# A change to a kernel

A Trainium2 kernel in raw Bass. Each change is traced through the code before it is run; then its result is given, and at the end why.

## The inputs

From the reference program:

~~~python
kernel_name = 'mk_seq_preln_d1_jaxref_r8_da3bb0'
~~~

The reference program's inputs, by name, type and shape:

~~~text
L0_attn_x: float32 [8, 512, 128]
L0_attn_Wq: float32 [128, 128]
L0_attn_bq: float32 [128]
L0_attn_Wk: float32 [128, 128]
L0_attn_bk: float32 [128]
L0_attn_Wv: float32 [128, 128]
L0_attn_bv: float32 [128]
L0_attn_Wo: float32 [128, 128]
L0_attn_bo: float32 [128]
L0_ffn_Wg_s: float32 [256, 128]
L0_ffn_Wu_s: float32 [256, 128]
L0_ffn_Wd_s: float32 [128, 256]
L0_ffn_Wg: float32 [8, 256, 128]
L0_ffn_Wu: float32 [8, 256, 128]
L0_ffn_Wd: float32 [8, 128, 256]
L0_ffn_Wr: float32 [8, 128]
L0_ffn_rb: float32 [8]
~~~

## The kernel

This version passes the check below. Parts that the changes do not touch are left out, as marked.

~~~python
from contextlib import ExitStack
import numpy as np
import concourse.bass as bass
from concourse import mybir
ALU = mybir.AluOpType
ACT = mybir.ActivationFunctionType
AX = mybir.AxisListType
F32 = mybir.dt.float32
F16 = mybir.dt.float16
U32 = mybir.dt.uint32
I32 = mybir.dt.int32
P = 128
ROWS, SEQ, DM = 8, 512, 128
HEADS, DK = 16, 8
GROUPS, PER = 4, 4
TT = SEQ // P
EXP, HID, CH = 9, 256, 2
ROUTED = EXP - 1
# ... lines 19 to 33 left out
XSCALE, WSCALE = 256.0, 64.0
# ... lines 35 to 39 left out
TO_WHOLE = 1.5 * 2.0 ** 23
SLOTS = 2 * GROUPS * TT
UNITS = SLOTS // 2
RING = 4
LAG = 4
LAST_SUMS = {0: 14, 2: 15}
TAIL = ROWS * SLOTS
TAIL_SUMS = {0: 14, 1: 15}
S_XT1, S_COPYX1, S_Q, S_SCALEQ, S_K, S_SCALEK, S_V = 1, 2, 3, 4, 8, 9, 11
S_QHI, S_QLO, S_KHI, S_KLO, S_PLACEV, S_KNEG = 5, 6, 10, 12, 13, 13
S_STOREQ, S_LOADQ, S_STOREK, S_LOADK = 7, 12, 14, 20
S_STATS1, S_AGGR1, S_POW1, S_APPLY1, S_ADDBO = 27, 28, 28, 29, 31
# ... lines 52 to 57 stand in the diff
PLACE_AT = {1: 2, 3: 3, 9: 4, 11: 5, 17: 6, 19: 7}
FIRST_SHIFT = 2
PREP_FIRST, PREP_EVERY = 12, 4
ROUTE_GROUPS = [(0, 1), (2, 3), (4, 5), (6,)]
DENSE = 7
GROUP_OF = {j: g for g, rows in enumerate(ROUTE_GROUPS) for j in rows}
# ... lines 64 to 70 stand in the diff
    return MAXN - TT * len(ROUTE_GROUPS[g]) + TT * ROUTE_GROUPS[g].index(j) + t
def scatter_slot(g, k):
    return SLOTS * (ROUTE_GROUPS[g][-1] + 1) + S_SCATTER + k
SCATTERS = [2 * TT * len(rows) for rows in ROUTE_GROUPS]
SHARED, SPARSE, FULL = "shared", "sparse", "full"
def plan():
    shared = [(SLOTS * (j + 1) + S_COPYX2 + 3, (SHARED, j, t, None)) for j in range(ROWS - 1) for t in range(TT)]
    sparse = [(scatter_slot(g, SCATTERS[g]) + 8, (SPARSE, g, i, None)) for g in range(len(ROUTE_GROUPS)) for i in range(GTILES[g])]
    tiles, slots = [], []
    for a in range(SLOTS + 1, TAIL, 2):
        queue = sparse if sparse and sparse[0][0] <= a else shared
        if queue and queue[0][0] <= a:
            tiles.append(queue.pop(0)[1])
            slots.append(a)
    late = [tile for _, tile in shared]
    dense = [(SHARED, DENSE, t, None) for t in range(TT)] + [(FULL, DENSE, t, e) for t in range(TT) for e in range(ROUTED)]
# ... lines 87 to 93 stand in the diff
        elif a >= TAIL + E_TILES and dense and other:
            tiles.append(dense.pop(0))
            slots.append(a)
        elif ready:
            tiles.append(sparse.pop(0)[1])
            slots.append(a)
        a += 1
    return tiles, slots
TILES, GU_SLOT = plan()
# ... lines 103 to 110 left out
HID_SLOT = GU_SLOT
ROUTED_TILES = [i for i, tile in enumerate(TILES) if tile[0] == SPARSE]
RANK = {i: r for r, i in enumerate(ROUTED_TILES)}
D_MAIN = sum(a < TAIL + 2 for a in D_SLOT)
GU_MAIN = sum(a < TAIL + 2 for a in GU_SLOT)
LAST_TILE = {}
for _i, _tile in enumerate(TILES):
    LAST_TILE[_tile[:2]] = _i
END = D_SLOT[-1] + 1
# ... lines 120 to 160 stand in the diff
Y_ACT = [i for i in ROUTED_TILES if D_SLOT[i] >= TAIL + 2]
READ_DVE = [i for i in range(NT) if i not in Y_ACT]
def at(slots):
    found = {}
    for i, a in enumerate(slots):
        found.setdefault(a, []).append(i)
    return found
GU_AT, D_AT, HID_AT, LO_AT = at(GU_SLOT), at(D_SLOT), at(HID_SLOT), at(LO_SLOT)
ROWS_AT, Y_AT = at(ROW_SLOT), at(Y_SLOT)
BATCH_AT = at([GU_SLOT[TILES.index((SPARSE, g, first, None))] - 1 for g, first, _ in BATCHES])
TURNED = 6
for _j in range(ROWS - TURNED):
    assert GU_SLOT[LAST_TILE[SHARED, _j]] < SLOTS * (_j + TURNED + 1) + S_XT2
# ... lines 174 to 182 stand in the diff
    return sum(len(rows) for rows in ROUTE_GROUPS[:g]) + row + 1
# ... lines 184 to 189 stand in the diff
            return ctx.enter_context(nc.sbuf_tensor(name, shape, dt))
        def ps(name, shape):
            return ctx.enter_context(nc.psum_tensor(name, shape, F32))
        def sem(name):
            return ctx.enter_context(nc.semaphore(name))
        def sems(name, n):
            return [sem(f"{name}{i}") for i in range(n)]
        def dram(name, shape, dt):
            return nc.dram_tensor(name, shape, dt, kind="Internal").ap()
        score = [ps(f"score{i}", [P, 2, SEQ]) for i in range(2)]
        o_ps, g_ps, d_ps, r_ps = (ps(n, [P, SEQ]) for n in ("o_ps", "g_ps", "d_ps", "r_ps"))
# ... lines 201 to 222 left out
        q_parts, k_parts, k_minus = (sb(n, [P, 2, SEQ], F16) for n in ("q_parts", "k_parts", "k_minus"))
        o_t = sb("o_t", [P, SEQ])
        x_pack = [sb(f"x_pack{i}", [P, TT, 2 * DM], F16) for i in range(4)]
        x2_t = [sb(f"x2_t{i}", [P, 2 * SEQ], F16) for i in range(TURNED)]
        first_q, first_k = (x2_t[i][:, :].rearrange("p (h t) -> p h t", h=2) for i in range(2))
        put_q_hi, put_q_lo, put_k_hi, put_k_lo = (
# ... lines 229 to 241 stand in the diff
        prob, rest = sb("prob", [P, TT, PAD]), sb("rest", [P, TT, PAD])
        top8, wanted = sb("top8", [P, TT, 8]), sb("wanted", [P, TT, 8])
        mask = [sb(f"mask{i}", [P, MAXN + 1, ROUTED], F16) for i in range(2)]
        weight = [sb(f"weight{i}", [P, MAXN, ROUTED]) for i in range(2)]
        place = [[sb(f"place{i}{c}", [P, MAXN], U32) for c in "ab"] for i in range(len(ROUTE_GROUPS))]
        share = [[sb(f"share{i}{c}", [P, MAXN]) for c in "ab"] for i in range(len(ROUTE_GROUPS))]
        expert = [sb(f"expert{i}", [P, MAXT], I32) for i in range(len(ROUTE_GROUPS))]
        spread, whole = sb("spread", [P, ROUTED]), sb("whole", [P, ROUTED])
        scan = [sb(f"scan{i}", [P, 2 * ROUTED]) for i in range(4)]
        before = sb("before", [P, ROUTED])
        pos, chosen = sb("pos", [P, MAXN, ROUTED]), sb("chosen", [P, MAXN, ROUTED])
        far, both = sb("far", [P, MAXN]), sb("both", [P, MAXN])
# ... lines 254 to 263 stand in the diff
        magic_step, magic_rows, bias_ready = sem("magic_step"), sem("magic_rows"), sem("bias_ready")
        staged, w_hi_ready, w_split = sems("staged", 2), sem("w_hi_ready"), sem("w_split")
        stats_done, mv_done, var_ready, rstd_ready = (
            sems(n, 2) for n in ("stats_done", "mv_done", "var_ready", "rstd_ready"))
        xn_ready, xs_ready, x_hi_ready, pack_ready = (sem(n) for n in ("xn_ready", "xs_ready", "x_hi_ready", "pack_ready"))
        res_ready = sem("res_ready")
        xt1_done, xt_ready = sem("xt1_done"), sem("xt_ready")
        q_done, k_done, v_done = sem("q_done"), sem("k_done"), sem("v_done")
        qf_ready, kf_ready, v_ready = sem("qf_ready"), sem("kf_ready"), sem("v_ready")
        q_hi_ready, k_hi_ready = sem("q_hi_ready"), sem("k_hi_ready")
        q_split, k_split, k_negated = sem("q_split"), sem("k_split"), sem("k_negated")
        q_stored, k_stored = sem("q_stored"), sem("k_stored")
        puts_clear, puts_ready, put_done = sem("puts_clear"), sem("puts_ready"), sem("put_done")
        q_placed, k_placed, q_loaded, k_loaded = sem("q_placed"), sem("k_placed"), sem("q_loaded"), sem("k_loaded")
        scored, sined, summed = sem("scored"), sem("sined"), sem("summed")
        o_ready, y_done, x1_done = sem("o_ready"), sem("y_done"), sem("x1_done")
        xt2_done, x2t_ready = sem("xt2_done"), sem("x2t_ready")
        r_done, logit_ready, tanh_ready = sem("r_done"), sem("logit_ready"), sem("tanh_ready")
# ... lines 282 to 288 stand in the diff
        half_summed, combined, out_stored = sem("half_summed"), sem("combined"), sem("out_stored")
        def x_row(b):
            return x_all[:, b * TT * DM:(b + 1) * TT * DM]
        def x_tile(b, t):
            return x_all[:, (b * TT + t) * DM:(b * TT + t + 1) * DM]
# ... lines 294 to 300 left out
        def wait_hi(engine, i):
            if i in HI_ACT:
                engine.wait_ge(hi_by_act, HI_ACT.index(i) + 1)
            else:
                engine.wait_ge(hi_by_dve, HI_DVE.index(i) + 1)
        def wait_lo(engine, i):
            if i in LO_DVE:
                engine.wait_ge(lo_by_dve, LO_DVE.index(i) + 1)
            else:
                engine.wait_ge(lo_by_pool, LO_POOL.index(i) + 1)
        def wait_read(engine, i):
            if i in Y_ACT:
# ... lines 313 to 324 stand in the diff
            out_rows = out.rearrange("b (t p) d -> p b t d", p=P)
            def load_x(b, loaded):
# ... lines 327 to 334 left out
            def store_q(n):
                sync.wait_ge(q_split, n + 1)
                hi, lo = (q_parts[:, i:i + 1, :] for i in range(2))
                sync.dma_start(q_four[:, 0:2], hi.broadcast_to([P, 2, SEQ])).then_inc(q_stored, 16)
                sync.dma_start(q_four[:, 2:4], lo.broadcast_to([P, 2, SEQ])).then_inc(q_stored, 16)
                sync.dma_start(q_three[:, 0:2], hi.broadcast_to([P, 2, SEQ])).then_inc(q_stored, 16)
                sync.dma_start(q_three[:, 2:3], lo).then_inc(q_stored, 16)
            def load_heads(tile, three, four, pairs, loaded):
                for i in range(2):
                    for row, n, store in ((0, 3, three), (32, 4, four)):
                        heads = store.rearrange("(j i d) g t -> i (d g) j t", j=PAIRS, i=2)
                        row += 64 * i
                        sync.dma_start(tile[row:row + DK * n, pairs, :], heads[i][:, pairs, :]).then_inc(loaded, 16)
# ... lines 348 to 352 left out
            def load_keys(n):
                sync.wait_ge(k_stored, 64 * n)
                load_heads(keys[n % 2], k_three, k_four, slice(0, PAIRS), k_loaded)
            def stage_weights(e):
                if e >= 2:
                    sync.wait_ge(w_split, e - 1)
                mine = stage[e % 2]
# ... lines 360 to 383 stand in the diff
            def store_last(t):
                wait_read(sync, TILES.index((FULL, DENSE, t, ROUTED - 1)))
                sync.dma_start(out_rows[:, DENSE, t], x_tile(DENSE, t)).then_inc(out_stored, 16)
# ... lines 387 to 394 left out
            for a in range(END + 1):
                b, s = divmod(a, SLOTS)
# ... lines 397 to 404 stand in the diff
                    stage_weights((a - PREP_FIRST + 6) // 2)
                if a in (SLOTS + 16, SLOTS + 18):
                    clear((a - SLOTS - 16) // 2)
# ... lines 408 to 427 left out
            for i in range(YR):
                sync.wait_ge(y_stored[i], 16 * len(range(i, len(ROUTED_TILES), YR)))
        @block.tensor
        def _(pe):
            def xt1(n):
# ... lines 433 to 439 left out
                for t in range(TT):
                    mm = pe.transpose(r_ps[:, t * P:(t + 1) * P], xn[:, t, :], id_s[:, :])
# ... lines 442 to 451 left out
            def project_v(n, bank):
                if n:
                    pe.wait_ge(kf_ready, n + 1)
                for t in range(TT):
                    mm = pe.matmul(bank[:, t * P:(t + 1) * P], xn_t[:, t * P:(t + 1) * P], wv_s[:, :],
                                   start=True, stop=True)
                mm.then_inc(v_done, 1)
            def scores(b, u):
# ... lines 460 to 470 left out
                for i in range(2):
                    rows = slice(64 * i, 64 * i + 64)
                    mm = pe.matmul(score[h][:, i, :], keys[b % 2][rows, 2 * j + h, kt * P:(kt + 1) * P],
                                   queries[b % 2][rows, 2 * j + h, :], start=True, stop=True)
                mm.then_inc(scored, 1)
            def sum_values(b, k):
                j, kt = k // TT, k % TT
                pe.wait_ge(sined, b * SLOTS + 2 * k + 2)
                if k == 0:
                    pe.wait_ge(v_ready, b + 1)
                    if b:
                        pe.wait_ge(o_ready, b)
                for i in range(PER):
                    h = (j * PER + i) * 32
                    mm = pe.matmul(o_ps[32 * i:32 * i + 32, :], vals[b % 2][:, kt, h:h + 32], attn[k % RING][:, i, :],
                                   start=(k == 0), stop=(k == UNITS - 1))
                mm.then_inc(summed, 1)
            def project_out(j):
# ... lines 489 to 491 left out
                else:
                    pe.wait_ge(logit_ready, j)
                    pe.wait_ge(pos_ready, sum(rows[-1] <= j - 1 for rows in ROUTE_GROUPS))
                for t in range(TT):
                    mm = pe.matmul(r_ps[:, t * P:(t + 1) * P], o_t[:, t * P:(t + 1) * P], wo_s[:, :],
                                   start=True, stop=True)
# ... lines 498 to 503 stand in the diff
                    pe.wait_ge(v_ready, j + 3)
                turned_rows = r_ps[:, :].bitcast(F16)
                for half in range(2):
                    for t in range(TT):
                        mm = pe.transpose(turned_rows[:, half * SEQ + t * P:half * SEQ + (t + 1) * P],
                                          x_pack[j % 4][:, t, half * DM:(half + 1) * DM], id16[:, :])
                mm.then_inc(xt2_done, 1)
            def route(j):
                pe.wait_ge(x2t_ready, j + 1)
                x_t = x2_t[j % TURNED]
                for t in range(TT):
                    here = r_ps[:, t * ROUTED:(t + 1) * ROUTED]
                    hi, lo = (x_t[:, half * SEQ + t * P:half * SEQ + (t + 1) * P] for half in range(2))
# ... lines 517 to 519 left out
                    mm = pe.matmul(here, lo, wr_lo[:, :], start=False, stop=True)
                mm.then_inc(r_done, 1)
            def ranks(g):
                last = ROUTE_GROUPS[g][-1]
                t0 = token_tile(g, ROUTE_GROUPS[g][0], 0)
                picked = mask[g % 2]
                pe.wait_ge(mask_ready, last + 1)
                pe.wait_ge(logit_ready, last + 1)
                pe.matmul(r_ps[:, t0 * ROUTED:(MAXN + 1) * ROUTED], upper[:, :],
                          picked[:, t0:MAXN + 1, :].rearrange("p t e -> p (t e)"), start=True, stop=False, skip_group_check=True)
                for t in range(t0, MAXN):
                    later = MAXN - t
                    mm = pe.matmul(r_ps[:, (t + 1) * ROUTED:(MAXN + 1) * ROUTED].rearrange("p (t e) -> p t e", e=ROUTED), ones[:, :],
# ... lines 533 to 538 stand in the diff
                _, found = nc.values_load_multi_w_load_instructions(
                    expert[g][0:1, first:end], engines=[mybir.EngineType.PE], min_val=0, max_val=(ROUTED - 1) * P,
                    skip_runtime_bounds_check_because="tile_experts clamps the table")
                for k, value in enumerate(found):
                    place_of[g, first + k] = value
            def piece(i, part):
                kind, row, t, e = TILES[i]
                if kind == SPARSE:
                    return part[:, :, :].rearrange("p e n -> p (e n)")[:, bass.ds(place_of[row, t], P)]
                return part[:, own(e + 1 if kind == FULL else 0), :]
# ... lines 549 to 557 stand in the diff
                pe.wait_ge(w_split, 1 if kind == SHARED else EXP)
                if i >= GU_MAIN + BANKS - 1:
                    pe.wait_ge(hid_ready, i - BANKS + 1)
# ... lines 561 to 563 left out
                for c in range(2 * CH):
                    here = bank[:, c * P:(c + 1) * P]
# ... lines 566 to 568 left out
                    mm = pe.matmul(here, lo_part, hi, start=False, stop=True)
                mm.then_inc(gu_done, 1)
            def down(i):
# ... lines 572 to 576 left out
                here = d_bank(i)
                for c in range(CH):
                    hi, lo = (half[i % HB][:, c * P:(c + 1) * P] for half in (hid_hi, hid_lo))
# ... lines 580 to 582 left out
                    mm = pe.matmul(here, hi, lo_part, start=False, stop=(c == CH - 1))
# ... lines 584 to 607 left out
            for a in range(END + 1):
# ... lines 609 to 640 left out
                if 1 <= b < ROWS:
                    if s == S_OUT:
                        project_out(b - 1)
                    if s == S_XT2:
                        xt2(b - 1)
                    if s == S_ROUTE:
# ... lines 647 to 652 stand in the diff
                    xt2(ROWS - 1)
                if tail == E_ROUTE:
                    route(ROWS - 1)
        @block.scalar
        def _(act):
            def copy_xt(n):
# ... lines 659 to 661 left out
                act.activation(xn_t[:, :], r_ps[:, :], ACT.Copy).then_inc(xt_ready, 1)
            def scale_q(n, bank):
# ... lines 664 to 666 left out
                act.activation(qf[:, :], bank, ACT.Identity, bias=bqs[:, 0:1], scale=float(QSCALE)).then_inc(qf_ready, 1)
# ... lines 668 to 672 left out
            def sine(b, u):
                k = u // 2
                act.wait_ge(scored, b * SLOTS + u + 1)
# ... lines 676 to 756 left out
        def _(dve):
            def norm_stats(n, which):
                for t in range(TT):
                    ins = dve.bn_stats(stats[which][:, t, :], x_tile(n, t))
                ins.then_inc(stats_done[which], 1)
            def norm_aggr(n, which):
                dve.wait_ge(stats_done[which], n + 1)
                for t in range(TT):
                    ins = dve.bn_aggr(mv[which][:, t, :], stats[which][:, t, :])
# ... lines 766 to 771 left out
            def norm_first(n, tiles):
# ... lines 773 to 775 left out
                for t in tiles:
                    ins = dve.tensor_scalar(xn[:, t, :], x_tile(n, t), mv[0][:, t, 0:1], rstd[0][:, t:t + 1], ALU.subtract, ALU.mult)
                ins.then_inc(xn_ready, 1)
            def norm_second(n, tiles):
                dve.wait_ge(rstd_ready[1], n + 1)
                for t in tiles:
                    ins = dve.tensor_scalar(xs[:, t, :], x_tile(n, t), mv[1][:, t, 0:1], rstd[1][:, t:t + 1], ALU.subtract, ALU.mult)
                ins.then_inc(xs_ready, 1)
            def place_v(n, bank):
                dve.wait_ge(v_done, n + 1)
                for t in range(TT):
                    src = bank[:, t * P:(t + 1) * P].rearrange("p (a j d) -> p a j d", a=PER, j=GROUPS)
                    bias = bv_s[:, :].rearrange("p (a j d) -> p a j d", a=PER, j=GROUPS)
                    base = vals[n % 2][:, t, :]
                    dst = bass.AP(base.tensor, base.offset, [base.ap[0], [32, PER], [PER * 32 + DK, GROUPS], [1, DK]])
                    ins = dve.tensor_tensor(dst, src, bias, ALU.add)
# ... lines 792 to 831 left out
            def split_weights(e):
                dve.wait_ge(w_hi_ready, e + 1)
                for k in range(PIECES):
                    ins = dve.scalar_tensor_tensor(out=w_lo[k][:, own(e), :], in0=stage[e % 2][:, k * P:(k + 1) * P], scalar=WSCALE,
# ... lines 836 to 850 left out
            def pack_lo(j):
                dve.wait_ge(x_hi_ready, j + 1)
                mine = x_pack[j % 4]
# ... lines 854 to 859 left out
            def top_two(j):
                step = 4 * j
# ... lines 862 to 864 left out
                for t in range(TT):
                    ins = dve.max(top8[:, t, :], prob[:, t, 0:ROUTED])
# ... lines 867 to 869 left out
            def choose(j):
                g = GROUP_OF.get(j, len(ROUTE_GROUPS))
                t0 = token_tile(g, j, 0) if j in GROUP_OF else 0
                step = 4 * j
                dve.wait_ge(top_step, step + 3)
                for t in range(TT):
                    ins = dve.match_replace(rest[:, t, :], wanted[:, t, :], prob[:, t, :], -2.0)
# ... lines 877 to 884 left out
            def parts(g):
                t0 = token_tile(g, ROUTE_GROUPS[g][0], 0)
                tiles, n = slice(t0, MAXN), MAXN - t0
# ... lines 888 to 902 left out
            def places(g):
                tiles = slice(token_tile(g, ROUTE_GROUPS[g][0], 0), MAXN)
# ... lines 905 to 909 left out
                dve.tensor_reduce(both[:, tiles], chosen[:, tiles, :], AX.X, ALU.add).then_inc(place_step, 1)
# ... lines 911 to 913 left out
                dve.tensor_scalar(place[g][1][:, tiles], far[:, tiles], -1.0, None, ALU.add).then_inc(places_ready, 1)
            def tile_experts(g):
                nt = GTILES[g]
                ends = scan[3][0:1, ROUTED:].unsqueeze(1).broadcast_to([1, nt, ROUTED])
                dve.tensor_tensor(started[0:1, 0:nt, :], ends, tile_no[0:1, 0:nt].unsqueeze(2).broadcast_to([1, nt, ROUTED]), ALU.is_le).then_inc(place_step, 1)
                settle(g, 10)
                dve.tensor_reduce(passed[0:1, 0:nt], started[0:1, 0:nt, :], AX.X, ALU.add).then_inc(place_step, 1)
                settle(g, 11)
                dve.tensor_scalar(expert[g][0:1, 0:nt], passed[0:1, 0:nt], float(ROUTED - 1), float(P), ALU.min, ALU.mult).then_inc(experts_ready, 1)
            def shares(g):
                t0 = token_tile(g, ROUTE_GROUPS[g][0], 0)
                tiles, n = slice(t0, MAXN), MAXN - t0
                w = weight[g % 2][:, tiles, :]
                dve.tensor_tensor(is_far[:, tiles, :], chosen[:, tiles, :], far[:, tiles].unsqueeze(2).broadcast_to([P, n, ROUTED]), ALU.is_equal).then_inc(place_step, 1)
                settle(g, 12)
                dve.tensor_tensor(far_w[:, tiles, :], is_far[:, tiles, :], w, ALU.mult).then_inc(place_step, 1)
                settle(g, 13)
                dve.tensor_tensor(near_w[:, tiles, :], w, far_w[:, tiles, :], ALU.subtract).then_inc(shares_ready, 1)
# ... lines 932 to 937 stand in the diff
                    wait_lo(dve, i - HR)
                dve.scalar_tensor_tensor(out=hid[i % HR][:, :], in0=gu_bank(i)[:, HID:2 * HID], scalar=UNSCALE * HSCALE, in1=gate[i % 2][:, :],
                                         op0=ALU.mult, op1=ALU.mult).then_inc(hid_ready, 1)
                if i in HI_ACT:
                    return
                dve.wait_ge(hid_ready, i + 1)
                if i >= HB:
                    dve.wait_ge(down_done, i - HB + 1)
                dve.tensor_copy(hid_hi[i % HB][:, :], hid[i % HR][:, :]).then_inc(hi_by_dve, 1)
            def hidden_lo(i):
                wait_hi(dve, i)
                dve.tensor_tensor(hid_lo[i % HB][:, :], hid[i % HR][:, :], hid_hi[i % HB][:, :], ALU.subtract).then_inc(lo_by_dve, 1)
            def read_down(i):
                kind, row, t, e = TILES[i]
                dve.wait_ge(down_done, i + 1)
                here = d_bank(i)
                if kind == SPARSE:
                    r = RANK[i]
                    if r >= YR:
                        dve.wait_ge(y_stored[r % YR], 16 * (r // YR))
                    dve.tensor_copy(y_sb[r % YR][:, :], here).then_inc(d_read, 1)
                    return
                if kind == FULL:
                    dve.wait_ge(weight_ready, ROWS)
                    wait_read(dve, TILES.index((FULL, row, t, e - 1) if e else (SHARED, row, t, None)))
                    scale = weight[len(ROUTE_GROUPS) % 2][:, t, e:e + 1]
                else:
                    dve.wait_ge(x1_done, row + 1)
                    scale = DOWN_UNSCALE
                dve.scalar_tensor_tensor(out=x_tile(row, t), in0=here, scalar=scale, in1=x_tile(row, t), op0=ALU.mult, op1=ALU.add).then_inc(d_read, 1)
# ... lines 968 to 981 stand in the diff
                dve.memset(matrix.rearrange("p j m -> p (j m)").bitcast(F32), 0.0).then_inc(puts_clear, 1)
            dve.wait_ge(ld_x0, 16)
# ... lines 984 to 986 left out
            dve.tensor_tensor(magic_sum[:, :], id_s[:, SUM_ROW:SUM_ROW + 1], id_s[:, 64 + SUM_ROW:64 + SUM_ROW + 1], ALU.add)
            dve.tensor_tensor(magic_back[:, :], id_s[:, BACK_ROW:BACK_ROW + 1], id_s[:, 64 + BACK_ROW:64 + BACK_ROW + 1], ALU.add).then_inc(magic_step, 1)
# ... lines 989 to 991 left out
            dve.tensor_scalar(two_back[:, :], magic_back[:, :], TWO_BACK_K, None, ALU.mult).then_inc(magic_step, 1)
# ... lines 993 to 997 left out
            dve.scalar_tensor_tensor(out=magic[:, :], in0=magic_sum[:, :], scalar=TWO_MAGIC_K, in1=two_back[:, :],
                                     op0=ALU.mult, op1=ALU.subtract).then_inc(magic_step, 1)
# ... lines 1000 to 1018 left out
            for a in range(END + 1):
# ... lines 1020 to 1065 left out
                if 1 <= b < ROWS:
                    j = b - 1
                    last = j in GROUP_OF and ROUTE_GROUPS[GROUP_OF[j]][-1] == j
# ... lines 1069 to 1104 left out
                if tail == E_LOGIT:
                    logits(ROWS - 1)
                if tail == E_TOP:
# ... lines 1108 to 1113 stand in the diff
                for g, row in combines_at(a):
                    combine(g, row, 0)
                for g, row in combines_at(a - 1):
                    combine(g, row, 1)
        @block.gpsimd
        def _(pool):
            def inv_sqrt(n, which):
                pool.wait_ge(var_ready[which], n + 1)
                pool.tensor_tensor(rstd[which][:, :], var_eps[which][:, :], minus_half[:, :], ALU.pow).then_inc(rstd_ready[which], 1)
            def add_bo(n):
                pool.wait_ge(xn_ready, 2 * n + 2)
                row = x_row(n).rearrange("p (t d) -> p t d", t=TT)
                pool.tensor_tensor(row, row, bo_s[:, :].unsqueeze(1).broadcast_to([P, TT, DM]), ALU.add).then_inc(res_ready, 1)
            def weights_hi(e):
                pool.wait_ge(staged[e % 2], 32 * (e // 2 + 1))
                for k in range(PIECES):
                    ins = pool.tensor_scalar(w_hi[k][:, own(e), :], stage[e % 2][:, k * P:(k + 1) * P], WSCALE, 1.0, ALU.mult, ALU.mult)
                ins.then_inc(w_hi_ready, 1)
            def hidden_lo(i):
                wait_hi(pool, i)
                pool.tensor_tensor(hid_lo[i % HB][:, :], hid[i % HR][:, :], hid_hi[i % HB][:, :], ALU.subtract).then_inc(lo_by_pool, 1)
            def scatter(g, row, t, c):
                j = ROUTE_GROUPS[g][row]
                tile = token_tile(g, j, t)
                if (row, t, c) == (0, 0, 0):
                    pool.wait_ge(places_ready, g + 1)
# ... lines 1140 to 1155 stand in the diff
            pool.wait_ge(consts, 1)
            inv_sqrt(0, 0)
            pool.wait_ge(xn_ready, 2)
# ... lines 1159 to 1161 left out
                pool.memset(mask[i][:, :, :], 0.0)
            for k in range(4):
                pool.memset(scan[k][:, :], 0.0)
# ... lines 1165 to 1170 stand in the diff
            pool.tensor_scalar(upper[:, :], lane[:, :], 0.0, 1.0, ALU.is_gt, ALU.mult)
            pool.wait_ge(ld_id, 16)
            pool.tensor_scalar(id16[:, :], id_s[:, :], 1.0, 1.0, ALU.mult, ALU.mult).then_inc(consts, 1)
            pool.wait_ge(ld_r, 16)
            pool.tensor_scalar(wr64[:, :], wr_s[:, :], WSCALE, 1.0, ALU.mult, ALU.mult).then_inc(table_step, 1)
            pool.wait_ge(table_step, 1)
            pool.tensor_scalar(wr_hi[:, :], wr64[:, :], 1.0, 1.0, ALU.mult, ALU.mult).then_inc(table_step, 1)
            pool.wait_ge(table_step, 2)
            pool.tensor_tensor(wr_lo[:, :], wr64[:, :], wr_hi[:, :], ALU.subtract).then_inc(consts, 1)
# ... lines 1180 to 1182 left out
            for a in range(END + 1):
# ... lines 1184 to 1196 left out
                e = prep_at(a)
                if e is not None:
# ... lines 1199 to 1206 stand in the diff
    from concourse.bass_utils import run_bass_kernel_spmd as _run
    order = np.arange(DM).reshape(PER, GROUPS, DK).transpose(1, 0, 2).reshape(-1)
# ... lines 1209 to 1227 left out
~~~

## The check

Each version is built for the chip and then run in the instruction-level simulator with its race detector on. The run must end, and the outputs must be finite and agree with the reference within bounds. A version can fail by a data race, a semaphore race, a deadlock, NaN or inf, wrong values, a read of memory that it has not written, or a refusal by the build. The simulator fills memory that was never written with NaN and refuses most reads of bytes that still belong to an earlier tile.

## Change 1, to the kernel above

~~~diff
--- before.py
+++ after.py
@@ -52,6 +52,8 @@
 S_COPYO, S_OUT, S_RES, S_STATS2, S_AGGR2, S_POW2, S_APPLY2, S_XHI, S_XLO = 3, 6, 7, 8, 9, 9, 11, 14, 15
 S_XT2, S_COPYX2, S_ROUTE, S_LOGIT, S_TANH, S_TOP, S_CHOOSE = 16, 17, 19, 20, 20, 21, 22
 S_PREFIX, S_DISPATCH, S_SCATTER = 23, 24, 27
+S_WHERE, S_LANES, S_VALUES, S_OWN, S_OWNERS = 1, (2, 4), 5, 14, 15
+E_WHERE, E_LANES, E_VALUES, E_OWN, E_OWNERS = 0, (1, 2), 4, 7, 8
 E_COPYO, E_OUT, E_RES, E_POW2, E_APPLY2, E_XHI, E_XLO = 1, 3, 3, 4, 5, 7, 8
 E_XT2, E_COPYX2, E_ROUTE, E_LOGIT, E_TANH, E_TOP, E_CHOOSE = 10, 10, 12, 12, 12, 13, 14
 E_TILES = 13
@@ -64,7 +66,7 @@
 GTILES = [2 * TT * len(rows) + ROUTED - 1 for rows in ROUTE_GROUPS]
 MAXT = max(GTILES)
 MAXN = TT * max(len(rows) for rows in ROUTE_GROUPS)
-XT, HR, HB, YR = 5, 5, 8, 6
+XT, HR, HB, YR = 3, 5, 8, 6
 BATCH = 6
 BANKS = 3
 def token_tile(g, j, t):
@@ -87,7 +89,7 @@
     a = TAIL
     while sparse or late or dense:
         ready = sparse and sparse[0][0] <= a
-        other = not ready or (a - TAIL) % 3 == 0
+        other = not ready or (a - TAIL) % 2 == 0
         if late and other:
             tiles.append(late.pop(0))
             slots.append(a)
@@ -120,41 +122,29 @@
 def batches():
     return [(g, a, min(a + BATCH, GTILES[g])) for g in range(len(ROUTE_GROUPS)) for a in range(0, GTILES[g], BATCH)]
 BATCHES = batches()
+LOADS = [range(RANK[TILES.index((SPARSE, g, k, None))], RANK[TILES.index((SPARSE, g, min(k + 1, GTILES[g] - 1), None))] + 1)
+         for g in range(len(ROUTE_GROUPS)) for k in range(0, GTILES[g], 2)]
+LOAD_OF = {r: n for n, ranks in enumerate(LOADS) for r in ranks}
 def row_slots():
     out = []
-    for r, i in enumerate(ROUTED_TILES):
-        g = TILES[i][1]
+    for n, ranks in enumerate(LOADS):
+        g = TILES[ROUTED_TILES[ranks[0]]][1]
         a = scatter_slot(g, SCATTERS[g]) + 1
-        if r >= XT:
-            a = max(a, GU_SLOT[ROUTED_TILES[r - XT]] + 1)
+        if n >= XT:
+            a = max(a, GU_SLOT[ROUTED_TILES[LOADS[n - XT][-1]]] + 1)
         out.append(max(a, out[-1]) if out else a)
     return out
 ROW_SLOT = row_slots()
 Y_SLOT = [D_SLOT[i] + 1 for i in ROUTED_TILES]
 LAST_RANK = [RANK[LAST_TILE[SPARSE, g]] for g in range(len(ROUTE_GROUPS))]
-def gather_slots():
-    taken = {scatter_slot(g, k) for g in range(len(ROUTE_GROUPS)) for k in range(SCATTERS[g])}
-    out = []
-    for g in range(len(ROUTE_GROUPS)):
-        a, mine = Y_SLOT[LAST_RANK[g]] + 6, []
-        while len(mine) < SCATTERS[g]:
-            if a not in taken:
-                mine.append(a)
-                taken.add(a)
-            a += 1
-        out.append(mine)
-    return out
-GATHER_SLOT = gather_slots()
-GATHERS_BEFORE = [sum(SCATTERS[:g]) for g in range(len(ROUTE_GROUPS))]
+def back_slot(g, row):
+    return Y_SLOT[LAST_RANK[g]] + 6 + row
 def combine_slot(g, row):
-    last = GATHER_SLOT[g][2 * TT * (row + 1) - 1]
-    if g == len(ROUTE_GROUPS) - 1:
-        return last + 6
-    return max(last + 8, TAIL + 16) if last + 8 >= TAIL else last + 8
+    a = back_slot(g, 0) + 4 + 3 * row
+    return max(a, TAIL + 16 + row) if a >= TAIL else a
 END = max(END, combine_slot(len(ROUTE_GROUPS) - 1, 0) + 3)
 HI_ACT = [i for i, a in enumerate(HID_SLOT) if a >= TAIL + 2]
-_gathering = {a for slots in GATHER_SLOT for a in slots}
-LO_DVE = [i for i in HI_ACT if HID_SLOT[i] + 1 in _gathering or GATHER_SLOT[-1][-1] <= HID_SLOT[i] <= GATHER_SLOT[-1][-1] + 3]
+LO_DVE = [i for i in HI_ACT if TILES[i][0] == SPARSE]
 HI_DVE = [i for i in range(NT) if i not in HI_ACT]
 LO_POOL = [i for i in range(NT) if i not in LO_DVE]
 LO_SLOT = [a + 1 if i in HI_ACT else a for i, a in enumerate(HID_SLOT)]
@@ -174,9 +164,8 @@
 def scatters_at(a):
     return [(g, k // (2 * TT), k // 2 % TT, k % 2) for g in range(len(ROUTE_GROUPS))
             for k in [a - scatter_slot(g, 0)] if 0 <= k < SCATTERS[g]]
-def gathers_at(a):
-    return [(g, k // (2 * TT), k // 2 % TT, k % 2) for g in range(len(ROUTE_GROUPS))
-            for k, slot in enumerate(GATHER_SLOT[g]) if slot == a]
+def backs_at(a):
+    return [(g, row) for g, rows in enumerate(ROUTE_GROUPS) for row in range(len(rows)) if back_slot(g, row) == a]
 def combines_at(a):
     return [(g, row) for g, rows in enumerate(ROUTE_GROUPS) for row in range(len(rows)) if combine_slot(g, row) == a]
 def combined_rows(g, row):
@@ -184,6 +173,14 @@
 def prep_at(a):
     e, off = divmod(a - PREP_FIRST, PREP_EVERY)
     return e if 0 <= e < EXP and off == 0 else None
+def owners_at(a, in_rows, in_tail):
+    b, s = divmod(a, SLOTS)
+    for g, rows in enumerate(ROUTE_GROUPS):
+        if b == rows[-1] + 2 and s == (in_rows if b < ROWS else in_tail):
+            return g
+    return None
+def owned_before(b):
+    return sum(rows[-1] + 2 <= b for rows in ROUTE_GROUPS)
 def sine_attention_moe_kernel(nc, x, wq, bq, wk, bk, wv, bv, wo, bo, wgu, wd, wr, rb, ident, out):
     with ExitStack() as ctx:
         def sb(name, shape, dt=F32):
@@ -229,13 +226,13 @@
             x_pack[i][:, :, :].rearrange("p t n -> p (t n)").rearrange("p (j m) -> p j m", j=PAIRS) for i in range(4))
         q_rest, k_rest = sb("q_rest", [P, 1]), sb("k_rest", [P, 1])
         w_hi, w_lo = ([sb(f"{n}{k}", [P, EXP, P], F16) for k in range(PIECES)] for n in ("w_hi", "w_lo"))
-        xt = [sb(f"xt{i}", [P, 2, P], F16) for i in range(XT)]
+        xt = [sb(f"xt{i}", [P, 2, 2 * P], F16) for i in range(XT)]
         gate = [sb(f"gate{i}", [P, HID]) for i in range(2)]
         hid = [sb(f"hid{i}", [P, HID]) for i in range(HR)]
         hid_hi = [sb(f"hid_hi{i}", [P, HID], F16) for i in range(HB)]
         hid_lo = [sb(f"hid_lo{i}", [P, HID], F16) for i in range(HB)]
         y_sb = [sb(f"y_sb{i}", [P, DM]) for i in range(YR)]
-        y_back = sb("y_back", [P, MAXN * 2 + SCATTERS[-1], DM])
+        y_back = sb("y_back", [P, MAXN * 2, DM])
         stage = [y_back[:, :, :].rearrange("p t n -> p (t n)")[:, i * WCOLS:(i + 1) * WCOLS] for i in range(2)]
         zeros = sb("zeros", [P, 2 * DM], F16)
         logit, tanh_z = sb("logit", [P, TT, ROUTED]), sb("tanh_z", [P, TT, ROUTED])
@@ -254,10 +251,14 @@
         is_far, far_w, near_w = (sb(n, [P, MAXN, ROUTED]) for n in ("is_far", "far_w", "near_w"))
         tile_no, started, passed = sb("tile_no", [P, MAXT]), sb("started", [P, MAXT, ROUTED]), sb("passed", [P, MAXT])
         lane = sb("lane", [P, P])
+        sorted_to, tile_raw, tile_of, lane_of = (sb(n, [P, MAXN, 2]) for n in ("sorted_to", "tile_raw", "tile_of", "lane_of"))
+        lane_no, home = sb("lane_no", [P, P]), sb("home", [P, MAXN, 2])
+        in_lane, home_in = sb("in_lane", [P, MAXN, 2, P], F16), sb("home_in", [P, MAXN, 2, MAXT], F16)
+        owner = [sb(f"owner{i}", [P, MAXT], U32) for i in range(len(ROUTE_GROUPS))]
         q_three, k_three = (dram(n, (P, 3, SEQ), F16) for n in ("q_three", "k_three"))
         q_four, k_four = (dram(n, (P, 4, SEQ), F16) for n in ("q_four", "k_four"))
         x_sorted = [dram(f"x_sorted{i}", (MAXT * P, 2 * DM), F16) for i in range(2)]
-        y_sorted = [dram(f"y_sorted{i}", (MAXT * P, DM), F32) for i in range(2)]
+        y_home = [dram(f"y_home{i}", (1 + 2 * MAXN * P, DM), F32) for i in range(len(ROUTE_GROUPS))]
         ld_x0, ld_x1, ld_x, ld_id, ld_qk, ld_wv, ld_small, ld_wo, ld_r = (
             sem(n) for n in ("ld_x0", "ld_x1", "ld_x", "ld_id", "ld_qk", "ld_wv", "ld_small", "ld_wo", "ld_r"))
         zeroed, lanes, consts, table_step = sem("zeroed"), sem("lanes"), sem("consts"), sem("table_step")
@@ -282,7 +283,9 @@
         top_step, mask_ready, weight_ready = sem("top_step"), sem("mask_ready"), sem("weight_ready")
         ranked, pos_ready, place_step, places_ready, experts_ready, shares_ready = (
             sem(n) for n in ("ranked", "pos_ready", "place_step", "places_ready", "experts_ready", "shares_ready"))
-        cleared, scattered, gathered = sem("cleared"), sem("scattered"), sems("gathered", 3)
+        where_step, tiles_found, lanes_found, lanes_ready, in_tile_ready, home_ready, own_done, owners_ready = (
+            sem(n) for n in ("where_step", "tiles_found", "lanes_found", "lanes_ready", "in_tile_ready", "home_ready", "own_done", "owners_ready"))
+        cleared, scattered, gathered = sem("cleared"), sem("scattered"), sems("gathered", 2)
         xt_loaded, y_stored = sems("xt_loaded", XT), sems("y_stored", YR)
         gu_done, gate_ready, hid_ready, hi_by_dve, hi_by_act, lo_by_pool, lo_by_dve, down_done, d_read, y_copied = (
             sem(n) for n in ("gu_done", "gate_ready", "hid_ready", "hi_by_dve", "hi_by_act", "lo_by_pool", "lo_by_dve", "down_done", "d_read", "y_copied"))
@@ -313,12 +316,8 @@
                 engine.wait_ge(y_copied, Y_ACT.index(i) + 1)
             else:
                 engine.wait_ge(d_read, READ_DVE.index(i) + 1)
-        def back_rows(g, row):
-            return 2 * MAXN if g == len(ROUTE_GROUPS) - 1 else row * 2 * TT
-        def gathers_of(g, row):
-            return gathered[2 if g == len(ROUTE_GROUPS) - 1 else row]
         def scattered_by(g):
-            return 16 * (GATHERS_BEFORE[g] + SCATTERS[g])
+            return 16 * sum(SCATTERS[:g + 1])
         @block.sync
         def _(sync):
             x_tiles = x.rearrange("b (t p) d -> p b t d", p=P)
@@ -360,24 +359,27 @@
                 sync.dma_start(mine[:, 0:2 * HID], wgu[e]).then_inc(staged[e % 2], 16)
                 sync.dma_start(mine[:, 2 * HID:].rearrange("p (c n) -> p c n", c=CH),
                                wd[e].rearrange("(c p) n -> p c n", p=P)).then_inc(staged[e % 2], 16)
-            def load_rows(r):
-                _, g, tile, _ = TILES[ROUTED_TILES[r]]
+            def load_rows(n):
+                ranks = LOADS[n]
+                _, g, tile, _ = TILES[ROUTED_TILES[ranks[0]]]
                 sync.wait_ge(scattered, scattered_by(g))
-                if r >= XT:
-                    sync.wait_ge(gu_done, ROUTED_TILES[r - XT] + 1)
-                sync.dma_start_transpose(xt[r % XT][:, :, :], x_sorted[g % 2][tile * P:(tile + 1) * P, :]).then_inc(xt_loaded[r % XT], 16)
+                if n >= XT:
+                    sync.wait_ge(gu_done, ROUTED_TILES[LOADS[n - XT][-1]] + 1)
+                sync.dma_start_transpose(xt[n % XT][:, :, 0:len(ranks) * P],
+                                         x_sorted[g % 2][tile * P:(tile + len(ranks)) * P, :]).then_inc(xt_loaded[n % XT], 16)
             def clear(i):
                 sync.wait_ge(zeroed, 1)
                 sync.dma_start(x_sorted[i].rearrange("(t p) n -> p t n", p=P),
                                zeros[:, :].unsqueeze(1).broadcast_to([P, MAXT, 2 * DM])).then_inc(cleared, 16)
-            def store_y(r):
-                i = ROUTED_TILES[r]
-                _, g, tile, _ = TILES[i]
-                if tile == 0 and g >= 2:
-                    for row in range(len(ROUTE_GROUPS[g - 2])):
-                        sync.wait_ge(gathered[row], 16 * 2 * TT * (g - 1))
-                wait_read(sync, i)
-                sync.dma_start(y_sorted[g % 2][tile * P:(tile + 1) * P, :], y_sb[r % YR][:, :]).then_inc(y_stored[r % YR], 16)
+            def load_back(g, row):
+                if row == 0:
+                    for i in range(YR):
+                        sync.wait_ge(y_stored[i], 16 * len(range(i, LAST_RANK[g] + 1, YR)))
+                if g:
+                    sync.wait_ge(combined, combined_rows(g - 1, row))
+                first = 1 + token_tile(g, ROUTE_GROUPS[g][row], 0) * 2 * P
+                sync.dma_start(y_back[:, row * 2 * TT:(row + 1) * 2 * TT, :],
+                               y_home[g][first:first + 2 * TT * P, :].rearrange("(k p) n -> p k n", p=P)).then_inc(gathered[row], 16)
             def store_row(j, count):
                 sync.wait_ge(combined, count)
                 sync.dma_start(out_rows[:, j], x_row(j).rearrange("p (t d) -> p t d", t=TT)).then_inc(out_stored, 16)
@@ -397,8 +399,8 @@
                 ahead = s - FIRST_SHIFT if b == 0 else s
                 for r in ROWS_AT.get(a, ()):
                     load_rows(r)
-                for r in Y_AT.get(a, ()):
-                    store_y(r)
+                for g, row in backs_at(a):
+                    load_back(g, row)
                 if s == 2 and b + 2 < ROWS:
                     load_x(b + 2, ld_x)
                 if a in (PREP_FIRST - 6, PREP_FIRST - 4):
@@ -498,6 +500,8 @@
                 mm.then_inc(y_done, 1)
             def xt2(j):
                 pe.wait_ge(pack_ready, j + 1)
+                if owned_before(j + 1):
+                    pe.wait_ge(owners_ready, owned_before(j + 1))
                 if j == 0:
                     pe.wait_ge(consts, 3)
                 if j + 2 < ROWS:
@@ -533,6 +537,16 @@
                                    picked[:, t:t + 1, :].broadcast_to([P, later, ROUTED]),
                                    start=False, stop=(later == 1), skip_group_check=True)
                 mm.then_inc(ranked, 1)
+            def own_places(g, b):
+                pe.wait_ge(lanes_ready, 2 * g + 2)
+                pe.wait_ge(home_ready, g + 1)
+                pe.wait_ge(v_ready, min(b + 2, ROWS))
+                pe.wait_ge(x1_done, b)
+                pairs = [(q, c) for q in range(token_tile(g, ROUTE_GROUPS[g][0], 0), MAXN) for c in range(2)]
+                for q, c in pairs:
+                    mm = pe.matmul(r_ps[:, 0:GTILES[g]], in_lane[:, q, c, :], home_in[:, q, c, 0:GTILES[g]],
+                                   start=((q, c) == pairs[0]), stop=((q, c) == pairs[-1]))
+                mm.then_inc(own_done, 1)
             place_of = {}
             def look_up(g, first, end):
                 pe.wait_ge(experts_ready, g + 1)
@@ -549,9 +563,10 @@
             def gate_up(i):
                 kind, row, t, e = TILES[i]
                 if kind == SPARSE:
-                    r = RANK[i]
-                    pe.wait_ge(xt_loaded[r % XT], 16 * (r // XT + 1))
-                    hi, lo = xt[r % XT][:, 0, :], xt[r % XT][:, 1, :]
+                    n = LOAD_OF[RANK[i]]
+                    first = (RANK[i] - LOADS[n][0]) * P
+                    pe.wait_ge(xt_loaded[n % XT], 16 * (n // XT + 1))
+                    hi, lo = (xt[n % XT][:, half, first:first + P] for half in range(2))
                 else:
                     pe.wait_ge(x2t_ready, row + 1)
                     hi, lo = (x2_t[row % TURNED][:, half * SEQ + t * P:half * SEQ + (t + 1) * P] for half in range(2))
@@ -647,6 +662,9 @@
                         route(b - 1)
                     if s == S_PREFIX and b - 1 in GROUP_OF and ROUTE_GROUPS[GROUP_OF[b - 1]][-1] == b - 1:
                         ranks(GROUP_OF[b - 1])
+                g = owners_at(a, S_OWN, E_OWN)
+                if g is not None:
+                    own_places(g, b)
                 if tail == E_OUT:
                     project_out(ROWS - 1)
                 if tail == E_XT2:
@@ -932,6 +950,46 @@
                 dve.tensor_reduce(share[g][1][:, tiles], far_w[:, tiles, :], AX.X, ALU.add)
                 dve.wait_ge(shares_ready, 2 * g + 1)
                 dve.tensor_reduce(share[g][0][:, tiles], near_w[:, tiles, :], AX.X, ALU.add).then_inc(shares_ready, 1)
+            def where(g):
+                tiles = slice(token_tile(g, ROUTE_GROUPS[g][0], 0), MAXN)
+                step = 3 * g
+                dve.wait_ge(places_ready, g + 1)
+                if g:
+                    dve.wait_ge(lanes_ready, 2 * g)
+                    dve.wait_ge(home_ready, g)
+                dve.scalar_tensor_tensor(out=sorted_to[:, tiles, 0], in0=both[:, tiles], scalar=-1.0, in1=far[:, tiles], op0=ALU.add, op1=ALU.subtract)
+                dve.tensor_scalar(sorted_to[:, tiles, 1], far[:, tiles], -1.0, None, ALU.add).then_inc(where_step, 1)
+                dve.wait_ge(where_step, step + 1)
+                dve.tensor_scalar(tile_raw[:, tiles, :], sorted_to[:, tiles, :], -63.5, 1.0 / P, ALU.add, ALU.mult).then_inc(where_step, 1)
+                dve.wait_ge(where_step, step + 2)
+                dve.tensor_scalar(tile_raw[:, tiles, :], tile_raw[:, tiles, :], TO_WHOLE, None, ALU.add).then_inc(where_step, 1)
+                dve.wait_ge(where_step, step + 3)
+                dve.tensor_scalar(tile_of[:, tiles, :], tile_raw[:, tiles, :], TO_WHOLE, None, ALU.subtract).then_inc(tiles_found, 1)
+                dve.wait_ge(tiles_found, g + 1)
+                dve.scalar_tensor_tensor(out=lane_of[:, tiles, :], in0=tile_of[:, tiles, :], scalar=-float(P), in1=sorted_to[:, tiles, :],
+                                         op0=ALU.mult, op1=ALU.add).then_inc(lanes_found, 1)
+            def mark_lanes(g, c):
+                t0 = token_tile(g, ROUTE_GROUPS[g][0], 0)
+                n = MAXN - t0
+                dve.wait_ge(lanes_found, g + 1)
+                if g:
+                    dve.wait_ge(own_done, g)
+                dve.tensor_tensor(in_lane[:, t0:MAXN, c, :], lane_no[:, :].unsqueeze(1).broadcast_to([P, n, P]),
+                                  lane_of[:, t0:MAXN, c].unsqueeze(2).broadcast_to([P, n, P]), ALU.is_equal).then_inc(lanes_ready, 1)
+            def mark_homes(g):
+                t0 = token_tile(g, ROUTE_GROUPS[g][0], 0)
+                n, nt = 2 * (MAXN - t0), GTILES[g]
+                here, mine = (part[:, t0:MAXN, :].rearrange("p q c -> p (q c)") for part in (tile_of, home))
+                if g:
+                    dve.wait_ge(own_done, g)
+                marks = home_in[:, t0:MAXN, :, 0:nt].rearrange("p q c i -> p (q c) i")
+                dve.tensor_tensor(marks, tile_no[:, 0:nt].unsqueeze(1).broadcast_to([P, n, nt]),
+                                  here.unsqueeze(2).broadcast_to([P, n, nt]), ALU.is_equal).then_inc(in_tile_ready, 1)
+                dve.wait_ge(in_tile_ready, g + 1)
+                dve.tensor_tensor(marks, marks, mine.unsqueeze(2).broadcast_to([P, n, nt]), ALU.mult).then_inc(home_ready, 1)
+            def owners(g):
+                dve.wait_ge(own_done, g + 1)
+                dve.tensor_scalar(owner[g][:, 0:GTILES[g]], r_ps[:, 0:GTILES[g]], 0.0, None, ALU.add).then_inc(owners_ready, 1)
             def hidden(i):
                 dve.wait_ge(gate_ready, i + 1)
                 if i >= HR:
@@ -968,14 +1026,14 @@
             def combine(g, row, c):
                 j = ROUTE_GROUPS[g][row]
                 if c == 0:
-                    dve.wait_ge(gathers_of(g, row), 16 * 2 * TT * (1 if g == len(ROUTE_GROUPS) - 1 else g + 1))
+                    dve.wait_ge(gathered[row], 16 * (g + 1))
                     wait_read(dve, LAST_TILE[SHARED, j])
                     dve.wait_ge(shares_ready, 2 * g + 2)
                 else:
                     dve.wait_ge(half_summed, combined_rows(g, row))
                 for t in range(TT):
                     tile = token_tile(g, j, t)
-                    ins = dve.scalar_tensor_tensor(out=x_tile(j, t), in0=y_back[:, back_rows(g, row) + 2 * t + c, :], scalar=share[g][c][:, tile:tile + 1],
+                    ins = dve.scalar_tensor_tensor(out=x_tile(j, t), in0=y_back[:, row * 2 * TT + 2 * t + c, :], scalar=share[g][c][:, tile:tile + 1],
                                                    in1=x_tile(j, t), op0=ALU.mult, op1=ALU.add)
                 ins.then_inc(combined if c else half_summed, 1)
             for matrix in (put_k_hi, put_k_lo, put_q_hi, put_q_lo):
@@ -1108,6 +1166,14 @@
                     top_two(ROWS - 1)
                 if tail == E_CHOOSE:
                     choose(ROWS - 1)
+                for step, in_rows, in_tail in ((where, S_WHERE, E_WHERE), (mark_homes, S_VALUES, E_VALUES), (owners, S_OWNERS, E_OWNERS)):
+                    g = owners_at(a, in_rows, in_tail)
+                    if g is not None:
+                        step(g)
+                for c in range(2):
+                    g = owners_at(a, S_LANES[c], E_LANES[c])
+                    if g is not None:
+                        mark_lanes(g, c)
                 e = prep_at(a - 1)
                 if e is not None:
                     split_weights(e)
@@ -1140,16 +1206,14 @@
                     pool.wait_ge(cleared, 32)
                 pool.indirect_dma_start(out=x_sorted[g % 2], out_offset=bass.IndirectOffsetOnAxis(ap=place[g][c][:, tile:tile + 1], axis=0),
                                         in_=x_pack[j % 4][:, t, :], in_offset=None).then_inc(scattered, 16)
-            def gather(g, row, t, c):
-                j = ROUTE_GROUPS[g][row]
-                tile = token_tile(g, j, t)
-                if (row, t, c) == (0, 0, 0):
-                    for i in range(YR):
-                        pool.wait_ge(y_stored[i], 16 * len(range(i, LAST_RANK[g] + 1, YR)))
-                    if 0 < g < len(ROUTE_GROUPS) - 1:
-                        pool.wait_ge(combined, combined_rows(g - 1, len(ROUTE_GROUPS[g - 1]) - 1))
-                pool.indirect_dma_start(out=y_back[:, back_rows(g, row) + 2 * t + c, :], out_offset=None, in_=y_sorted[g % 2],
-                                        in_offset=bass.IndirectOffsetOnAxis(ap=place[g][c][:, tile:tile + 1], axis=0)).then_inc(gathers_of(g, row), 16)
+            def send_home(r):
+                i = ROUTED_TILES[r]
+                _, g, tile, _ = TILES[i]
+                if tile == 0:
+                    pool.wait_ge(owners_ready, g + 1)
+                wait_read(pool, i)
+                pool.indirect_dma_start(out=y_home[g], out_offset=bass.IndirectOffsetOnAxis(ap=owner[g][:, tile:tile + 1], axis=0),
+                                        in_=y_sb[r % YR][:, :], in_offset=None).then_inc(y_stored[r % YR], 16)
             pool.memset(minus_half[:, :], -0.5)
             pool.memset(vals[0][:, :, :], 0.0)
             pool.memset(vals[1][:, :, :], 0.0).then_inc(consts, 1)
@@ -1165,6 +1229,8 @@
             pool.memset(ones[:, :], 1.0)
             pool.memset(zeros[:, :], 0.0).then_inc(zeroed, 1)
             pool.iota(tile_no[:, :], [[1, MAXT]], base=0, channel_multiplier=0, allow_small_or_imprecise_dtypes=True)
+            pool.iota(lane_no[:, :], [[1, P]], base=0, channel_multiplier=0, allow_small_or_imprecise_dtypes=True)
+            pool.iota(home[:, :, :].rearrange("p q c -> p (q c)"), [[P, 2 * MAXN]], base=1, channel_multiplier=1, allow_small_or_imprecise_dtypes=True)
             pool.iota(lane[:, :], [[1, P]], base=0, channel_multiplier=-1, allow_small_or_imprecise_dtypes=True).then_inc(lanes, 1)
             inv_sqrt(1, 0)
             pool.wait_ge(lanes, 1)
@@ -1199,8 +1265,8 @@
                     weights_hi(e)
                 for which in scatters_at(a):
                     scatter(*which)
-                for which in gathers_at(a):
-                    gather(*which)
+                for r in Y_AT.get(a, ()):
+                    send_home(r)
 def kernel(L0_attn_x, L0_attn_Wq, L0_attn_bq, L0_attn_Wk, L0_attn_bk, L0_attn_Wv, L0_attn_bv, L0_attn_Wo, L0_attn_bo,
            L0_ffn_Wg_s, L0_ffn_Wu_s, L0_ffn_Wd_s, L0_ffn_Wg, L0_ffn_Wu, L0_ffn_Wd, L0_ffn_Wr, L0_ffn_rb):
     import concourse.bacc as _bacc
~~~

### Trace

1. The hunks in order.
 - Constants: S_WHERE…E_OWNERS slots; XT 5→3; tail interleave modulus 3→2.
 - Slots: LOADS pairs sparse tiles; gather slots become `back_slot`; `combine_slot` and LO_DVE change; `backs_at`, `owners_at`, `owned_before` are new.
 - Memory: `xt` widened, `y_back` 24→16 tiles, new SBUF tables (`in_lane`, `home_in`, `owner`…), `y_home` replaces `y_sorted`.
 - Semaphores: eight new ones, `gathered` 3→2.
 - SP: `load_rows` transposes two tiles; `store_y` goes; `load_back` comes.
 - PE: `own_places` into r_ps; `xt2` gains a wait; `gate_up` indexes pairs.
 - DVE: `where`, `mark_lanes`, `mark_homes`, `owners`. Pool: two iotas, and `send_home` instead of `gather`.

2. Plan. SLOTS=32, TAIL=256. Sparse readiness is 115, 179, 243, 267. Groups 0 and 1 run at 115..159 and 179..223; group 2 starts at 243 with seven tiles. In the tail, late shared row 6 takes 256, 258, 260, 262. Group 2 ends at 281, and group 3 runs 283..311 on odd slots. Sparse tiles leave one list in order, so ranks are contiguous within a pair.

3. Do the pairs match? GTILES are 23, 23, 23, 15; `LOADS` gives 12+12+12+8 loads. For k=22, `min(k + 1, GTILES[g] - 1)` is 22: one tile, and `0:len(ranks) * P` shrinks to 128. `gate_up` waits `16 * (n // XT + 1)` and takes `first` 0 or 128. Reuse waits for gu_done of the last tile of load n-3. Its slot precedes the first tile of n by five sparse tiles, so SP issues before PE needs it. The destination [128,2,256] meets source [256,256]; 2-byte dtype, 256 rows a multiple of 16, SBUF destination and an SP queue meet the Trainium skill's DMA transpose constraints. All transposes stay on one stream.

4. Arithmetic. `both` minus 1 minus `far` is the near place, `far` minus 1 the far one. For s=0, (0-63.5)/128 = -0.496 rounds to 0; s=127 gives +0.496, also 0; s=128 gives 0.504, so 1. Lanes are s-128·tile. `home` is 1+p+128(2q+c), at most 1+127+1920 = 2048. Does fp16 `home_in` hold it? Integers up to 2048 are exact in fp16, so yes, with none to spare. The matmul has at most one non-zero term for each (lane, tile), summed in fp32; unused lanes get 0.

5. Hazards among the new tables on DVE. `where` waits where_step 3g+1, +2, +3, then tiles_found g+1: four instructions per group, three where_step increments, which agrees with `step = 3 * g`. For g≥1 it waits lanes_ready 2g and home_ready g before overwriting. `mark_lanes` and `mark_homes` wait own_done g before rewriting matmul operands. The in-place multiply waits in_tile_ready. `lane_no` and `home` are written by Pool before `inv_sqrt(1, 0)`, whose rstd increment normalization of row 1 awaits, long before slot 97.

6. r_ps. At b=3, s=14, `own_places` waits x1_done 3 (row 2's projection read) and v_ready 5 (row 4's values placed). The same v_ready count, j+3 with j=2, guards `xt2`. Then `xt2(2)` waits owners_ready `owned_before(3)` = 1. In the tail, b=8: x1_done 8, v_ready 8, at 263; E_OUT is 259 and E_XT2 266, which waits owners_ready 4. Shapes are 23 or 15 fp32 columns, one bank. `start` is on the first pair only. DVE reads after own_done. The bank is never shared by two engines here. The bodies that choose Q/K banks are not printed.

7. Does the owner table exist in time? Owners for g=0 are at 111, and its first gate_up is at 115. For g=3 owners are at 264, first tile at 283. `send_home` waits owners_ready g+1 at tile 0, and Pool order covers the rest. Every token has two distinct places, so each home row read is written once: group 3 reads rows 1025..2048 of 2049 and its tiles q=4..7 supply exactly those.

8. Removed waits. Old `gather` also held Pool until group g's outputs were complete, which ordered reuse of x_sorted[g % 2]. Scatter for g=2 starts at 219. Pool has by then run group 0's `send_home`, each with `wait_read`, hence down, gate_up and the transposes finished. For g=3 scatter starts at 251, after group 1's sends soon past 223. Closed. `y_sorted` reuse vanishes because each group has its own `y_home`.

9. y_back. `load_back` waits the full y_stored counts, and for g≥1 combined for (g-1,row). gathered[0] reaches 16, 32, 48, 64 and gathered[1] 16, 32, 48, equal to `16 * (g + 1)`. Stage aliases need 2·768=1536 of 2048 columns; weights were split before any sparse gate_up. Combine order stays by group: groups 0 and 1 well before the tail, group 2 near 296 and 299, group 3 near 326 (D_SLOT's lag is not printed). Shared tiles of rows 4, 5, 6 end at 239 and 262, so no combine waits on a later DVE read.

10. Deadlock through Pool? `send_home` comes last in its slot and waits for a read of a down issued one slot earlier, whose hidden_lo Pool or DVE already did. LO_DVE is now the sparse HI_ACT tiles; `wait_lo` and both semaphores derive from that list. SP's `load_back` waits only on downs seven slots back. No cycle appears.

11. Row 0 of `y_home`. Unused lanes of several tiles all scatter to row 0, and up to six sends can be in flight. Is that a race? The Trainium skill's DMA page says repeated indices in one DMA leave one writer's data, and two DMAs are not ordered. The bytes overlap with nothing ordering them, yet `load_back` starts at row 1 or later, so no value depends on it. Whether the detector resolves dynamic rows on one Pool queue is not shown. This stays the riskiest access.

12. Space: xt +512, in_lane +4096, home_in +736, owner +368, small tables +256, lane_no +512, home +64, y_back −4096: +2448 bytes per partition; the total cannot be formed. Semaphores grow by five.

13. Weighing: values, counts and slots agree. An open place is unordered writes to the dummy row 0, never read; `first = 1 + …` keeps it out of every result. The forecast is a pass, with a data race on that row the main alternative.

Verdict before the run: it passes the check (chance of passing: 69 in 100).

### Result

The version failed with a data race.

~~~text
RaceCondition: Single-core race (core 0)
WRITE(y_home0) without proper synchronization with prior op WRITE(y_home0) that updates y_stored2 to 16, but this WRITE only waited on y_stored2 >= 0. Both are SDMA packets (numbered per (queue, engine) ring, over the whole run, in the order their producers registered them): prior is packets on SWDGE queue 0 (qPoolDynamic) engines 0,1,2,3,4,5,6,7,8,9,10,11,12,13,14,15 (#18 on engine 0); current is packets on SWDGE queue 0 (qPoolDynamic) engines 10,11,12,13,14,15 (#21 on engine 0): the two DMAs spray these bytes over their engines differently (or the simulator does not know which engine moves w [cut]
Prior Instruction I-12299 :  PL DMACopy out=[dt.float32@y_home0_set:[[128, 2049], [1, 128]]] in=[dt.float32@y_sb2_set:[[128, 128], [1, 128]], dt.uint32@owner0_set+2:[[23, 128], [1, 1]], R[Pool_last_index_12297]] queue=qPoolDynamic mode=Copy oob_is_err=True cce_op=AluOpType.bypass single_packet=False ant_dge_precooked=False  update:S[y_stored2]+=16
Current Instruction I-12319 :  PL DMACopy out=[dt.float32@y_home0_set:[[128, 2049], [1, 128]]] in=[dt.float32@y_sb5_set:[[128, 128], [1, 128]], dt.uint32@owner0_set+5:[[23, 128], [1, 1]], R[Pool_last_index_12317]] queue=qPoolDynamic mode=Copy oob_is_err=True cce_op=AluOpType.bypass single_packet=False ant_dge_precooked=False  update:S[y_stored5]+=16
~~~

## Trying a fix

Step 11 found this fault: unused lanes carry owner 0, so the prior DMA (tile 2, `y_sb2`, `owner0_set+2`) and the current one (tile 5, `y_sb5`, `owner0_set+5`) can both write row 0 of `y_home0` unordered. Each unused lane needs its own row, which keeps the sends overlapping. The message is cut.

~~~diff
--- before.py
+++ after.py
@@ -254,4 +254,5 @@
         sorted_to, tile_raw, tile_of, lane_of = (sb(n, [P, MAXN, 2]) for n in ("sorted_to", "tile_raw", "tile_of", "lane_of"))
         lane_no, home = sb("lane_no", [P, P]), sb("home", [P, MAXN, 2])
+        spare_row, spare_of = sb("spare_row", [P, MAXT]), sb("spare_of", [P, MAXT])
         in_lane, home_in = sb("in_lane", [P, MAXN, 2, P], F16), sb("home_in", [P, MAXN, 2, MAXT], F16)
         owner = [sb(f"owner{i}", [P, MAXT], U32) for i in range(len(ROUTE_GROUPS))]
@@ -259,5 +260,5 @@
         q_four, k_four = (dram(n, (P, 4, SEQ), F16) for n in ("q_four", "k_four"))
         x_sorted = [dram(f"x_sorted{i}", (MAXT * P, 2 * DM), F16) for i in range(2)]
-        y_home = [dram(f"y_home{i}", (1 + 2 * MAXN * P, DM), F32) for i in range(len(ROUTE_GROUPS))]
+        y_home = [dram(f"y_home{i}", (1 + 2 * MAXN * P + MAXT * P, DM), F32) for i in range(len(ROUTE_GROUPS))]
         ld_x0, ld_x1, ld_x, ld_id, ld_qk, ld_wv, ld_small, ld_wo, ld_r = (
             sem(n) for n in ("ld_x0", "ld_x1", "ld_x", "ld_id", "ld_qk", "ld_wv", "ld_small", "ld_wo", "ld_r"))
@@ -953,5 +954,5 @@
             def where(g):
                 tiles = slice(token_tile(g, ROUTE_GROUPS[g][0], 0), MAXN)
-                step = 3 * g
+                step = 4 * g
                 dve.wait_ge(places_ready, g + 1)
                 if g:
@@ -990,5 +991,9 @@
             def owners(g):
                 dve.wait_ge(own_done, g + 1)
-                dve.tensor_scalar(owner[g][:, 0:GTILES[g]], r_ps[:, 0:GTILES[g]], 0.0, None, ALU.add).then_inc(owners_ready, 1)
+                nt = GTILES[g]
+                dve.scalar_tensor_tensor(out=spare_of[:, 0:nt], in0=r_ps[:, 0:nt], scalar=0.0, in1=spare_row[:, 0:nt],
+                                         op0=ALU.is_equal, op1=ALU.mult).then_inc(where_step, 1)
+                dve.wait_ge(where_step, 4 * g + 4)
+                dve.tensor_tensor(owner[g][:, 0:nt], r_ps[:, 0:nt], spare_of[:, 0:nt], ALU.add).then_inc(owners_ready, 1)
             def hidden(i):
                 dve.wait_ge(gate_ready, i + 1)
@@ -1232,4 +1237,5 @@
             pool.iota(lane_no[:, :], [[1, P]], base=0, channel_multiplier=0, allow_small_or_imprecise_dtypes=True)
             pool.iota(home[:, :, :].rearrange("p q c -> p (q c)"), [[P, 2 * MAXN]], base=1, channel_multiplier=1, allow_small_or_imprecise_dtypes=True)
+            pool.iota(spare_row[:, :], [[P, MAXT]], base=1 + 2 * MAXN * P, channel_multiplier=1, allow_small_or_imprecise_dtypes=True)
             pool.iota(lane[:, :], [[1, P]], base=0, channel_multiplier=-1, allow_small_or_imprecise_dtypes=True).then_inc(lanes, 1)
             inv_sqrt(1, 0)
~~~

Unused lanes now get rows 2049 to 4992, one for each tile and lane, while used lanes keep rows 1 to 2048, so no two sends of a group share a row. `where_step` counts four per group, and `owners(g)` precedes `where(g + 1)`. Two small SBUF tables add 184 bytes per partition to a total that cannot be formed. The main risk is a later fault in the tail or in `load_back` that this race hid. Chance of passing: 77 in 100.

The patched version passed the check.

The pass confirms that giving each unused lane its own row removes the reported race; the patched version was not run on a chip. The patch cures the fault and adds no wait between sends, so their overlap and the whole change stay. It gives up 184 bytes of SBUF per partition and 2944 more rows in each `y_home`. No second place shows the slip. The hunks were tested only together.

## Why change 1 failed

The Trainium skill's DMA page gives the rule: a completion semaphore orders two DMAs, and a shared queue does not. Before the change, `store_y` wrote whole tiles at distinct rows of `y_sorted`, and its waits on `gathered` covered their reuse, so no two stores in flight met.

On a chip only row 0 would be uncertain, and `first = 1 + token_tile(...) * 2 * P` never reads it: by the code only the checker objects (not run).

The trace in hindsight. Step 11 went wrong at its close. It had the overlap, then rested on "no value depends on it" and on "Whether the detector resolves dynamic rows on one Pool queue is not shown". The check text settles the first: a version fails by a data race, with no exemption for unread bytes. The second gave no ground for a pass, since row 0 is common to two sends whether or not the detector tells rows apart: step 11 itself cited that two DMAs are not ordered, and the printed waits order a send only after the one six ranks earlier, through `read_down`. Step 13 repeated the error by letting "never read" outweigh an unordered write.

Of the rows of `y_home`, step 7 checked only that those that are read are written once, leaving the lanes without an owner to step 11. The trace named no second fault, and the patched version showed none. Three smaller statements are wrong without bearing on the result. Step 3 puts the last tile of load n-3 five sparse tiles before the first tile of load n, but for the first two loads of each group after the first it is four, because the last load of a group holds one tile (load 12 starts at rank 23, and load 9 ends at rank 19). Step 5 gives `where` four instructions per group, but it issues six, with four waits between them; its three `where_step` increments are right. Step 10 says that `load_back` waits only on downs, but it waits on `y_stored` and, for `g` of 1 or more, on `combined`, as step 9 has it.

To carry over. When a scatter sends unused lanes to one dummy row, check whether two such DMAs can be in flight with no semaphore wait between them: the overlapping writes are a race under this check even if that row is never read.
